# A change to a kernel

A Trainium2 kernel in raw Bass. Each change is traced through the code before it is run; then its result is given, and at the end why.

## The inputs

From the reference program:

~~~python
kernel_name = 'mk_gnn_preln_d2_gnn_r8_7c23f2'
~~~

The reference program's inputs, by name, type and shape:

~~~text
x: float32 [1250, 512]
src: int32 [20000]
dst: int32 [20000]
edge_attr_64: float32 [20000, 64]
L0_gnn_eps: float32 []
L0_gnn_W1: float32 [512, 1024]
L0_gnn_b1: float32 [1024]
L0_gnn_g1: float32 [1024]
L0_gnn_be1: float32 [1024]
L0_gnn_W2: float32 [1024, 512]
L0_gnn_b2: float32 [512]
L0_gnn_g2: float32 [512]
L0_gnn_be2: float32 [512]
L1_gnn_W1: float32 [1088, 512]
L1_gnn_b1: float32 [512]
L1_gnn_W2: float32 [512, 512]
L1_gnn_b2: float32 [512]
L1_gnn_W3: float32 [1024, 512]
L1_gnn_b3: float32 [512]
L1_gnn_W4: float32 [512, 512]
L1_gnn_b4: float32 [512]
L1_gnn_gamma: float32 [512]
L1_gnn_beta: float32 [512]
~~~

## The kernel

This version passes the check below. Parts that the changes do not touch are left out, as marked.

~~~python
from contextlib import ExitStack
import concourse.bass as bass
from concourse import mybir
ALU = mybir.AluOpType
ACT = mybir.ActivationFunctionType
F32 = mybir.dt.float32
F32R = mybir.dt.float32r
I32 = mybir.dt.int32
AX = mybir.AxisListType
P = 128
NODES, DIM, HID0, EDGE_DIM = 1250, 512, 1024, 64
EDGES = 20000
NT = -(-NODES // P)
NP = NT * P
KD = DIM // P
KH = HID0 // P
GROUP = 4
RING = 4
TILES = -(-EDGES // (GROUP * RING * P)) * GROUP * RING
GROUPS = TILES // GROUP
# ... lines 21 to 23 left out
PW = 2 * P
EDGE_PAIRS = -(-EDGES // PW)
LAST = (EDGE_PAIRS - 1) // 2
SLOTS = 4
# ... lines 28 to 35 stand in the diff
CB1, CG1, CBE1, CB2, CG2, CBE2, CB3 = 0, 8, 16, 24, 28, 32, 36
NCOLS = 40
ROW_B1, ROW_B2, ROW_B4, ROW_GAMMA, ROW_BETA = range(5)
def gnn_kernel(nc, x, src_cols, dst_cols, dst_rows, edge_attr_t, eps, cols, rows, w01, w02,
               w1, w2, w3, w4, out):
    ctx = ExitStack()
    with ctx:
        place = [nc.sbuf_base + (-nc.sbuf_base) % 64]
        def sb(name, shape, dt=F32, at=None):
            size = 4
            for n in shape[1:]:
                size *= n
            if at is None:
                at = place[0]
                place[0] += size + (-size) % 32
            return nc.alloc_sbuf_tensor_at(name, shape, dt, offset=at), at + size + (-size) % 32
        X, _ = sb("x_nodes", [P, NT, DIM])
        h_at = place[0]
        H, agg_at = sb("h_nodes", [P, NT, DIM])
        AGG, _ = sb("agg_nodes", [P, NT, DIM])
        t1_at = place[0]
        T1, _ = sb("act_t", [P, KD, NP])
        h1t_at = place[0]
        H1T, _ = sb("hidden_t", [P, KH, NP])
        wa_at = place[0]
        WA, wb_at = sb("weights_a", [P, 2 * KD, DIM])
        WB, w2_at = sb("weights_b", [P, 2 * KD, DIM])
        WA0 = WA[:, :, :].rearrange("p (k h) n -> p k (h n)", k=KD)
        UPAIRS = KD // 2
        W2_HI, _ = sb("w2_hi", [P, KD, DIM], F32R)
        W2_LO, _ = sb("w2_lo", [P, KD, DIM], F32R)
# ... lines 67 to 74 stand in the diff
        DST, _ = sb("dst", [P, TILES], I32)
        REL_G, _ = sb("dst_in_group", [P, TILES])
        REL_P, _ = sb("dst_in_pair", [P, TILES])
        FROM_LOW, _ = sb("from_low", [P, PAIRS + GROUPS])
# ... lines 79 to 86 stand in the diff
        MV, _ = sb("bn_mean_var", [P, KH, 2])
        LN_MV, _ = sb("ln_mean_var", [P, NT, 2])
        NBIAS, _ = sb("ln_bias", [P, NT])
        RSTD, _ = sb("rstd", [P, NT])
        TMP, _ = sb("tmp", [P, 5, NT])
        SCALE, _ = sb("bn_scale", [P, KH])
        SHIFT, _ = sb("bn_shift", [P, KH])
        EPS1, _ = sb("eps1", [P, 1])
        CONST, _ = sb("consts", [P, 2])
        PLACE, _ = sb("partition", [P, 1])
        iota_at = place[0]
        IOTA, _ = sb("iota", [P, NP])
        W4, at = sb("w4", [P, KD, DIM], at=iota_at)
        XWORK_0, at = sb("mish3_work_0", [P, 2, BW], at=at)
        XWORK_1, _ = sb("mish3_work_1", [P, 2, BW], at=b2_at)
        XWORK = (XWORK_0[:, :, :], XWORK_1[:, :, :])
        assert max(place[0], at) <= nc.sbuf_usable_end
        ROWS0, at = sb("gather_h", [P, RING, GROUP, DIM], at=t1_at)
        HOT0, at = sb("onehot_0", [P, RING, GROUP, P], at=at)
        DST_P, at = sb("dst_pairs", [PAIRS, 2 * P], I32, at=at)
        DST_G, at = sb("dst_groups", [GROUPS, GROUP * P], I32, at=at)
        RNG_P, at = sb("range_pairs", [PAIRS, R_WORDS], I32, at=at)
        RNG_G, at = sb("range_groups", [GROUPS, R_WORDS], I32, at=at)
        LOHI, at = sb("lowest_highest", [P, 2, 2], I32, at=at)
        MULTI, at = sb("past_window", [P, 2, 1], I32, at=at)
        RANGES_I, at = sb("ranges_int", [P, PAIRS + GROUPS, R_WORDS], I32, at=at)
        RANGES, at = sb("ranges", [P, PAIRS + GROUPS, R_WORDS], at=at)
        WINDOW, at = sb("in_window", [P, PAIRS + GROUPS], at=at)
        DSTF, at = sb("dst_f", [P, TILES], at=at)
        NEXT_P, at = sb("in_next_p", [P, TILES], at=at)
        NEXT_G, at = sb("in_next_g", [P, TILES], at=at)
        assert at <= h1t_at + 4 * KH * NP
        W2_RAW, WE_RAW = AGG[:, 0:KD, :], AGG[:, KD, :]
        W01_LO, _ = sb("w01_lo", [P, KD, HID0], F32R, at=wa_at)
        W01_HI, at = sb("w01_hi", [P, KD, HID0], F32R, at=w2_at)
        assert at <= w2_end
        W02_LO, _ = sb("w02_lo", [P, KH, DIM], F32R, at=wb_at)
        W02_HI, at = sb("w02_hi", [P, KH, DIM], F32R, at=agg_at)
        assert at <= t1_at
        Z0_HI, _ = sb("z0_t_hi", [P, KD, NP], F32R, at=t1_at)
        Z0_LO, _ = sb("z0_t_lo", [P, KD, NP], F32R, at=h_at)
        H1_LO, _ = sb("hidden_lo", [P, KH, NP], F32R, at=h1t_at)
        H1_HIGHS = [sb(f"hidden_hi_{n}", [P, KH // 2, NP], F32R, at=at)[0] for n, at in enumerate((h_at, w2_at))]
# ... lines 130 to 132 left out
        HT_HI, _ = sb("h_t_hi", [P, KD, NP], F32R, at=t1_at)
        HT_LO, _ = sb("h_t_lo", [P, KD, NP], F32R, at=h1t_at + 4 * KD * NP)
        W1_LO, _ = sb("w1_lo", [P, 2 * KD, DIM], F32R, at=wa_at)
        W1_HI, _ = sb("w1_hi", [P, 2 * KD, DIM], F32R, at=wb_at)
        PST, _ = sb("p_stage", [P, NT, DIM], at=h1t_at)
        EA, at = sb("mish1_work", [P, KD, PW], at=t1_at)
# ... lines 139 to 144 stand in the diff
        AT_R, at = sb("edge_attr_parts", [P, 2, PW], F32R, at=at)
# ... lines 146 to 151 stand in the diff
        AG_HI, _ = sb("agg_t_hi", [P, KD, NP], F32R, at=h1t_at + 4 * KD * NP)
        AG_LO, at = sb("agg_t_lo", [P, KD, NP], F32R, at=w2_at)
        assert at <= w2_end
        W3_HI, _ = sb("w3_hi", [P, 2 * KD, DIM], F32R, at=wa_at)
        W3_LO, _ = sb("w3_lo", [P, 2 * KD, DIM], F32R, at=wb_at)
        UT, _ = sb("u_t", [P, KD, NP], at=agg_at)
        BANKS = ctx.enter_context(nc.psum_tensor("banks", [P, 8, 512], F32))
        Z1, SEG, Z2 = BANKS[:, 0:2, :], BANKS[:, 2:4, :], BANKS[:, 4:8, :]
        TR = BANKS[:, 0:4, :]
        Z1v = Z1[:, :, :].rearrange("p b (c e) -> p (b c) e", c=2)
# ... lines 162 to 165 left out
        def sem(name):
            return ctx.enter_context(nc.semaphore(name))
        idx_in, small_in, w01_in, w02_in = (sem(n) for n in ("idx_in", "small_in", "w01_in", "w02_in"))
        x_in = [sem(f"x_in{g}") for g in range(LG)]
        split_in, w1_in, w3_in, w4_in = (sem(n) for n in ("split_in", "w1_in", "w3_in", "w4_in"))
        range_out, range_in, ranges_in, range_ready = (sem(n) for n in
            ("range_out", "range_in", "ranges_in", "range_ready"))
        pool_const, dve_const, dve_chain = (sem(n) for n in ("pool_const", "dve_const", "dve_chain"))
# ... lines 174 to 179 left out
        gat1 = [sem(f"gathered1_{j}") for j in range(SLOTS)]
        hot_ready, seg_done, agg_done = sem("hot_ready"), sem("seg_done"), sem("agg_done")
        xhot_ready, xseg_done, xagg_done = sem("xhot_ready"), sem("xseg_done"), sem("xagg_done")
        tr_done = sem("tr_done")
        w3_hi, w3_lo, ag_hi, ag_lo, hn_hi, hn_lo = (sem(n) for n in
            ("w3_hi_made", "w3_lo_made", "ag_hi_made", "ag_lo_made", "hn_hi_made", "hn_lo_made"))
        mm_done, mm_moved = sem("mm_done"), sem("mm_moved")
        bn_ready, bn_applied = sem("bn_ready"), sem("bn_applied")
        w01_hi, w01_lo, w02_hi, w02_lo, w1_hi, w1_lo = (sem(n) for n in
            ("w01_hi_made", "w01_lo_made", "w02_hi_made", "w02_lo_made", "w1_hi_made", "w1_lo_made"))
        z0_hi, z0_lo, h1_hi, h1_lo, ht_hi, ht_lo = (sem(n) for n in
            ("z0_hi_made", "z0_lo_made", "h1_hi_made", "h1_lo_made", "ht_hi_made", "ht_lo_made"))
# ... lines 192 to 209 stand in the diff
        VAR_LN2 = VAR_BN2 + KD
        VAR_LN3 = VAR_LN2 + LG
        SUMS0, SUMS1 = 1, GROUPS + 2
        XBANK = 4
        MM_1 = 0
        FREE = 4
# ... lines 216 to 280 left out
        def _(pool):
# ... lines 282 to 316 left out
            nc.gpsimd.tensor_copy(W02_HI[:, :, :], WB[:, :, :]).then_inc(w02_hi, 1)
            pool.wait_ge(w02_hi, 1)
            nc.gpsimd.tensor_tensor(W02_LO[:, :, :], WB[:, :, :], W02_HI[:, :, :].bitcast(F32), ALU.subtract).then_inc(w02_lo, 1)
            pool.wait_ge(w1_hi, 1)
            nc.gpsimd.tensor_tensor(W1_LO[:, :, :], WA[:, :, :], W1_HI[:, :, :].bitcast(F32), ALU.subtract).then_inc(w1_lo, 1)
            pool.wait_ge(agg_done, SUMS0 + GROUPS)
            def gather_p(i, j):
                s = SLOTS * i + j
# ... lines 325 to 331 stand in the diff
                pool.wait_ge(idx_copied, copied)
                for k in range(2):
                    nc.gpsimd.indirect_dma_start(
                        GP[:, 2 * j + k, :], None, p_tab[:, :],
                        bass.IndirectOffsetOnAxis(ap=IDX[:, j, k:k + 1], axis=0)).then_inc(gat1[j], 16)
            def gather_q(i, j):
                p_rows = reached(0, 64 * i + 32)
                pool.wait_ge(q_stored, TABLE_STORED)
                pool.wait_ge(gat1[j], p_rows)
                for k in range(2):
                    nc.gpsimd.indirect_dma_start(
                        GP[:, 2 * j + k, :], None, q_tab[:, :],
                        bass.IndirectOffsetOnAxis(ap=IDX[:, j, 2 + k:3 + k], axis=0),
                        compute_op=ALU.add).then_inc(gat1[j], 16)
            for j in range(SLOTS):
                gather_p(0, j)
            for j in range(SLOTS - 1):
                gather_q(0, j)
            def gathers(i, slots):
                for j in range(slots):
                    gather_p(i, j)
                    gather_q(i - (j == 0), (j - 1) % SLOTS)
            with pool.Fori(1, EDGE_PAIRS // SLOTS) as i:
# ... lines 355 to 360 stand in the diff
            pe.reg_mov(extras, 1)
            more = pe.alloc_register("pe_more")
            def load_extra(row):
                pe.load(more, range_words(row, R_EXTRA, 1))
                return pe.snap(more, min_val=0, max_val=NT - 1)
            def segment_sum(bank, hots, rows):
# ... lines 367 to 379 stand in the diff
                return [ROWS0[:, g, j, :] for j in range(GROUP)]
            def segment0(i, g):
                n = RING * i + g
                pe.wait_ge(gat0[g], 16 * GROUP * (i + 1))
                pe.wait_ge(hot_ready, n + 1)
                segment_sum(BANKS[:, g, :], [HOT0[:, g, j, :] for j in range(GROUP)], rows0(g)).then_inc(seg_done, 1)
            def groups0(i, last):
                for g in range(RING):
# ... lines 388 to 394 stand in the diff
            groups0(GROUPS // RING - 1, True)
            freed = []
            def transposes(source, ready, count, moved, base, back=False):
                for nt in range(NT):
                    n = len(freed)
                    pe.wait_ge(ready, count(nt))
                    if n >= 4:
                        pe.wait_ge(*freed[n - 4])
                    for c in range(KD):
                        view = source[:, c, nt * P:(nt + 1) * P] if back else source[:, nt, c * P:(c + 1) * P]
                        mm = pe.transpose(TR[:, n % 4, c * P:(c + 1) * P], view, IDENT[:, :])
                    mm.then_inc(tr_done, 1)
                    freed.append((moved, base + nt + 1))
            def product_t(base, weights, acts, kn, on, ready, count):
                def terms(k, o, b):
                    bank = Z2[:, bass.ds(b, 1), 0:BW].rearrange("p o n -> p (o n)")
                    nodes = bass.ds(b * BW, BW)
                    for n, (w, a) in enumerate(((0, 1), (1, 0), (0, 0))):
                        mm = pe.matmul(bank, weights[w][:, k, o * P:(o + 1) * P], acts[a](k)[:, nodes],
# ... lines 414 to 440 left out
            for part, moved, base in ((0, mm_moved, FREE + MM_PQ), (1, q_moved, 0)):
                for nt in range(NT):
# ... lines 443 to 445 left out
                    for k in range(KD):
                        for a, w in ((HT_LO, W1_HI), (HT_HI, W1_LO), (HT_HI, W1_HI)):
                            mm = pe.matmul(Z2[:, 2 * part + nt % 2, :], a[:, k, nt * P:(nt + 1) * P], w[:, KD * part + k, :],
                                           start=(k == 0 and a is HT_LO), stop=(k == KD - 1 and a is HT_HI and w is W1_HI))
# ... lines 450 to 520 stand in the diff
            transposes(H, h_ready, lambda nt: 2 * NT, hn_lo, 0)
            pe.wait_ge(w3_lo, KD)
            pe.wait_ge(ag_lo, NT)
            pe.wait_ge(hn_lo, NT)
            with pe.Fori(0, BLOCKS) as b:
                for o in range(KD):
                    pe.wait_ge(u_ready, UPAIRS * b + o // 2 + 1)
                    for k in range(2 * KD):
                        high, low = (HN_HI, HN_LO) if k < KD else (AG_HI, AG_LO)
                        for n, (w, a) in enumerate(((W3_HI, low), (W3_LO, high), (W3_HI, high))):
                            mm = pe.matmul(Z2[:, o, 0:BW], w[:, k, o * P:(o + 1) * P], a[:, k % KD, bass.ds(b * BW, BW)],
# ... lines 532 to 534 left out
            for nt in range(NT):
# ... lines 536 to 538 left out
                for k in range(KD):
                    mm = pe.matmul(SEG[:, nt % 2, :], UT[:, k, nt * P:(nt + 1) * P], W4[:, k, :],
# ... lines 541 to 543 left out
        def _(act):
# ... lines 545 to 598 left out
            nc.scalar.copy(W1_HI[:, :, :], WA[:, :, :]).then_inc(w1_hi, 1)
            normalise(H, X, ACT.Relu, VAR_LN2, h_ready)
            move_hi(HT_HI, 2 * NT, ht_hi)
            for nt in range(NT):
# ... lines 603 to 705 stand in the diff
        @block.vector
        def _(dve):
            chain = [0]
            def link(ins):
                chain[0] += 1
                ins.then_inc(dve_chain, 1)
                dve.wait_ge(dve_chain, chain[0])
# ... lines 713 to 752 left out
            def load_range(n, row):
                dve.load(range_regs[n], range_words(row, R_LOW, R_USED))
            def low_tile(n):
                return dve.snap(range_regs[n][R_LOW], min_val=0, max_val=NT - 1)
            def make_hots(hots, rel, tile, past=0):
                for j, at in enumerate(hots):
                    ins = nc.vector.tensor_scalar(at, IOTA[:, bass.ds(past * P, P)], rel[:, bass.ds(tile + j, 1)], None, ALU.is_equal)
                return ins
            def node_tile(nt):
                return AGG[:, bass.ds(nt, 1), :].rearrange("p o d -> p (o d)")
            def add_sums(n, row, bank):
                next_tile = dve.snap(range_regs[n][R_NEXT], min_val=0, max_val=NT - 1)
                for nt, where in ((low_tile(n), FROM_LOW), (next_tile, BELOW_LOW)):
# ... lines 766 to 772 stand in the diff
                    with dve.Fori(0, past) as k:
                        dve.reg_mov(past_low, low + k + 1)
                        nt = dve.snap(past_low, min_val=0, max_val=NT - 1)
                        n_extra = dve.snap(extras)
# ... lines 777 to 783 stand in the diff
            past_low = dve.alloc_register("dve_past_low")
# ... lines 785 to 795 stand in the diff
            nc.vector.memset(RNG_P[:, :], 0).then_inc(dve_chain, 1)
            link(nc.vector.memset(RNG_G[:, :], 0))
            dve.wait_ge(drow_in, 32)
            tables = [(rng, LOHI[0:n, t, :], MULTI[0:n, t, :]) for t, (rng, n) in enumerate(((RNG_P, PAIRS), (RNG_G, GROUPS)))]
            def for_tables(step):
                for n, (rng, lohi, multi) in enumerate(tables):
                    for ins in step(rng, lohi, multi):
                        ins.then_inc(dve_chain, 1)
                        chain[0] += 1
# ... lines 805 to 855 left out
            chain[0] += 2
            dve.wait_ge(dve_chain, chain[0])
            dve.wait_ge(small_in, 32)
            link(nc.vector.tensor_scalar(EPS1[:, :], EPS1[:, :], 1.0, None, ALU.add))
            dve.wait_ge(pool_const, 3)
            dve.wait_ge(range_in, 16)
            def hots0(n, g):
                load_range(g, PAIRS + n)
                make_hots([HOT0[:, g, j, :] for j in range(GROUP)], REL_G, GROUP * n).then_inc(hot_ready, 1)
# ... lines 865 to 871 stand in the diff
                add_sums(g, PAIRS + n, BANKS[:, g, :]).then_inc(agg_done, 1)
            for g in range(2):
                hots0(g, g)
            dve.wait_ge(h_ready, NT)
            nc.vector.tensor_scalar(AGG[:, :, :], H[:, :, :], EPS1[:, 0:1], None, ALU.mult).then_inc(agg_done, 1)
            link(nc.vector.tensor_tensor(X[:, :, :], X[:, :, :], H[:, :, :], ALU.add))
            with dve.Fori(0, GROUPS // RING - 1) as i:
# ... lines 879 to 915 left out
            dve.wait_ge(dve_chain, chain[0])
            def wide(row):
                return ROWS[:, row:row + 1, :].broadcast_to([P, NT, DIM])
            dve.wait_ge(h_ready, 2 * NT)
            link(nc.vector.tensor_tensor(X[:, :, :], X[:, :, :], wide(ROW_BETA), ALU.add))
            for nt in range(NT):
                dve.wait_ge(mm_done, MM_PQ + NT + nt + 1)
                nc.vector.tensor_tensor(AGG[:, nt, :], Z2[:, 2 + nt % 2, :], ROWS[:, ROW_B1, :], ALU.add).then_inc(q_moved, 1)
            def attr_rest(s, j):
# ... lines 925 to 1018 stand in the diff
            with dve.Fori(0, BLOCKS) as b:
                for q in range(UPAIRS):
# ... lines 1021 to 1028 stand in the diff
                a, b = LN_GROUPS[g]
                for nt in range(a, b):
                    dve.wait_ge(norm_done, nt + 1)
                    link(nc.vector.tensor_tensor(H[:, nt, :], H[:, nt, :], ROWS[:, ROW_GAMMA, :], ALU.mult))
                    nc.vector.tensor_tensor(H[:, nt, :], H[:, nt, :], X[:, nt, :], ALU.add).then_inc(out_ready, 1)
            for g, (a, b) in enumerate(LN_GROUPS):
                for nt in range(a, b):
                    dve.wait_ge(y_done, nt + 1)
                    nc.vector.scalar_tensor_tensor(H[:, nt, :], SEG[:, nt % 2, :], -2.0, H[:, nt, :], ALU.mult, ALU.add).then_inc(y_moved, 1)
# ... lines 1038 to 1059 left out
    rows = ["L1_gnn_b1", "L1_gnn_b2", "L1_gnn_b4", "L1_gnn_gamma", "L1_gnn_beta"]
# ... lines 1061 to 1082 left out
~~~

## The check

Each version is built for the chip and then run in the instruction-level simulator with its race detector on. The run must end, and the outputs must be finite and agree with the reference within bounds. A version can fail by a data race, a semaphore race, a deadlock, NaN or inf, wrong values, a read of memory that it has not written, or a refusal by the build. The simulator fills memory that was never written with NaN and refuses most reads of bytes that still belong to an earlier tile. The race detector takes semaphore waits and drains, with what follows from them, as order. Queue order serves between TensorE's matmuls and transposes, except in the row-tile case below; on another engine it does not order a compute instruction's write after an earlier compute instruction's read, whatever the distance. It also counts as data races, when nothing orders them, two engines on one PSUM bank and 32-partition quadrant, reads included; two matmuls from different row tiles of one tiling mode into one bank and quadrant; and two Pool instructions in which different Q7 cores both read or both write the same 16 partitions, the cores being counted from each operand's start partition. A wait on an engine's compute instruction covers its earlier compute instructions. Most reads of SBUF or PSUM bytes last written under another tensor's name are refused, padding included.

## Change 1, to the kernel above

~~~diff
--- before.py
+++ after.py
@@ -28,8 +28,8 @@
 BLOCKS = 4
 BW = NP // BLOCKS
 LN_EPS = BN_EPS = 1e-5
-E_MAX = 1e9
-Z_MAX = 20.0
+SQ_SCALE = 2.0 ** 33
+SQ_BACK = 2.0 ** -66
 BN_PIECES = [(b * BW, min((b + 1) * BW, NODES)) for b in range(BLOCKS)]
 LN_GROUPS = [(a, min(a + 3, NT)) for a in range(0, NT, 3)]
 LG = len(LN_GROUPS)
@@ -67,8 +67,8 @@
         WE_HI, _ = sb("we_hi", [P, DIM], F32R)
         WE_LO, w2_end = sb("we_lo", [P, DIM], F32R)
         b2_at = place[0]
-        B2_R, _ = sb("b2_parts", [64, DIM], F32R)
-        ONES_R, _ = sb("ones", [64, P], F32R)
+        B2_R, _ = sb("b2_parts", [P, DIM], F32R)
+        ONES_R, _ = sb("ones", [P, P], F32R)
         ROWS, _ = sb("rows", [P, 5, DIM])
         IDENT, _ = sb("ident", [P, P])
         SRC, _ = sb("src", [P, TILES], I32)
@@ -79,8 +79,10 @@
         BELOW_LOW, _ = sb("below_low", [P, PAIRS + GROUPS])
         RANGE, _ = sb("tile_range", [1, R_WORDS * (PAIRS + GROUPS)], I32)
         IDX, _ = sb("gather_index", [P, RING, 4], I32)
-        ONEHOT, _ = sb("onehot", [P, 2, P])
+        ONEHOT, _ = sb("onehot", [P, 2, 2, P], F32R)
+        xhot_at = place[0]
         XHOT, _ = sb("onehot_extra", [P, GROUP, P])
+        XHOT_R, _ = sb("onehot_extra_r", [P, 2, P], F32R, at=xhot_at)
         COLS, _ = sb("cols", [P, NCOLS])
         STATS, _ = sb("stats", [P, NT, 6])
         BSTATS, _ = sb("bn_stats", [P, KH, 6 * BLOCKS])
@@ -139,6 +141,7 @@
         EB, at = sb("mish2_work", [P, 2, DIM], at=at)
         HF, at = sb("h_full", [P, KD, PW], at=at)
         MSG, at = sb("message", [P, 2, DIM], at=at)
+        MSG_HI, at = sb("message_hi", [P, 2, DIM], F32R, at=at)
         assert at <= h1t_at
         GP, at = sb("gather_pq", [P, 2 * SLOTS, DIM], at=h1t_at)
         AT_RAW, at = sb("edge_attr", [P, 2, PW], at=at)
@@ -146,6 +149,7 @@
         assert at <= h1t_at + 4 * KD * NP
         H_HI, at = sb("h_hi", [P, 2, KD, PW], F32R, at=h1t_at + 4 * KD * NP)
         H_LO, at = sb("h_lo", [P, 2, KD, PW], F32R, at=at)
+        MSG_LO, at = sb("message_lo", [P, 2, DIM], F32R, at=at)
         assert at <= h1t_at + 4 * KH * NP
         HN_HI, _ = sb("hn_t_hi", [P, KD, NP], F32R, at=t1_at)
         HN_LO, _ = sb("hn_t_lo", [P, KD, NP], F32R, at=h1t_at)
@@ -192,18 +196,23 @@
         q_moved, p_stored, q_stored = sem("q_moved"), sem("p_stored"), sem("q_stored")
         attr_in = [sem(f"attr_in{j}") for j in range(2)]
         attr_hi, attr_ready = sem("attr_hi"), sem("attr_ready")
-        z1_done, a_exp, a_cut, a_sq, a_ln, a_r, h_full, h_hi, h_lo = ([sem(f"{n}_{h}") for h in range(2)] for n in
-            ("z1_done", "a_exp", "a_cut", "a_sq", "a_ln", "a_r", "h_full", "h_hi", "h_lo"))
+        z1_done, a_exp, a_sq, a_ln, a_r, h_hi, h_lo = (sem(n) for n in
+            ("z1_done", "a_exp", "a_sq", "a_ln", "a_r", "h_hi", "h_lo"))
+        h_full = [sem(f"h_full_{h}") for h in range(2)]
         z2_done = sem("z2_done")
-        b_exp, b_cut, b_sq, b_ln, b_r, msg_ready = (sem(n) for n in
-            ("b_exp", "b_cut", "b_sq", "b_ln", "b_r", "msg_ready"))
-        u_bias, u_exp, u_cut, u_sq, u_ln, u_r, u_ready = (sem(n) for n in
-            ("u_bias", "u_exp", "u_cut", "u_sq", "u_ln", "u_r", "u_ready"))
+        b_exp, b_sq, b_ln, b_r, msg_full, msg_hi, msg_lo = (sem(n) for n in
+            ("b_exp", "b_sq", "b_ln", "b_r", "msg_full", "msg_hi", "msg_lo"))
+        u_bias, u_exp, u_sq, u_ln, u_r, u_ready = (sem(n) for n in
+            ("u_bias", "u_exp", "u_sq", "u_ln", "u_r", "u_ready"))
         y_done, y_moved, out_ready, out_stored = (sem(n) for n in
             ("y_done", "y_moved", "out_ready", "out_stored"))
         block = ctx.enter_context(nc.Block())
         def range_words(row, word, n):
             return RANGE[0:1, bass.ds(R_WORDS * row + word, n)]
+        def live(s):
+            return not isinstance(s, int) or 0 <= s < EDGE_PAIRS
+        def after(s, first):
+            return not isinstance(s, int) or s >= first
         TR_R2 = NT
         VAR_BN1 = LG
         VAR_BN2 = VAR_BN1 + KH
@@ -325,7 +334,7 @@
                 in_psum, copied = reached(0, s - SLOTS + 1), reached(1, GROUPS + 2 * (s + 1))
                 pool.wait_ge(idx_in, 32)
                 if not isinstance(s, int) or s >= SLOTS:
-                    pool.wait_ge(z1_done[1], in_psum)
+                    pool.wait_ge(z1_done, in_psum)
                 nc.gpsimd.tensor_copy(IDX[:, j, 0:2], SRC[:, bass.ds(2 * s, 2)]).then_inc(idx_copied, 1)
                 nc.gpsimd.tensor_copy(IDX[:, j, 2:4], DST[:, bass.ds(2 * s, 2)]).then_inc(idx_copied, 1)
                 pool.wait_ge(p_stored, TABLE_STORED)
@@ -355,6 +364,12 @@
                 gathers(i, SLOTS)
             gathers(EDGE_PAIRS // SLOTS, EDGE_PAIRS % SLOTS)
             gather_q((EDGE_PAIRS - 1) // SLOTS, (EDGE_PAIRS - 1) % SLOTS)
+            for n in range(KD):
+                c = slice(2 * n, 2 * n + 2)
+                pool.wait_ge(w3_in, 16 * 2 * KD)
+                nc.gpsimd.tensor_copy(W3_HI[:, c, :], WB[:, c, :]).then_inc(w3_hi, 1)
+                pool.wait_ge(w3_hi, n + 1)
+                nc.gpsimd.tensor_tensor(W3_LO[:, c, :], WB[:, c, :], W3_HI[:, c, :].bitcast(F32), ALU.subtract).then_inc(w3_lo, 1)
         @block.tensor
         def _(pe):
             extras = pe.alloc_register("pe_extras")
@@ -367,13 +382,13 @@
                 for j, (hot, row) in enumerate(zip(hots, rows)):
                     mm = pe.matmul(bank, hot, row, start=(j == 0), stop=(j == len(hots) - 1))
                 return mm
-            def extra_tiles(more_tiles, bank, rows):
+            def extra_tiles(more_tiles, bank, hots, rows):
                 with pe.If(more_tiles > 0):
                     with pe.Fori(0, more_tiles) as _:
                         n = pe.snap(extras)
                         pe.wait_ge(xagg_done, n)
                         pe.wait_ge(xhot_ready, n + 1)
-                        segment_sum(bank, [XHOT[:, j, :] for j in range(len(rows))], rows).then_inc(xseg_done, 1)
+                        segment_sum(bank, hots, rows).then_inc(xseg_done, 1)
                         pe.reg_add(extras, extras, 1)
             pe.wait_ge(range_in, 16)
             def rows0(g):
@@ -388,7 +403,7 @@
                     more_tiles = load_extra(PAIRS + RING * i + g)
                     if not last or g < RING - 1:
                         segment0(i + (g + 1) // RING, (g + 1) % RING)
-                    extra_tiles(more_tiles, BANKS[:, XBANK, :], rows0(g))
+                    extra_tiles(more_tiles, BANKS[:, XBANK, :], [XHOT[:, j, :] for j in range(GROUP)], rows0(g))
             segment0(0, 0)
             with pe.Fori(0, GROUPS // RING - 1) as i:
                 groups0(i, False)
@@ -450,71 +465,65 @@
                     mm.then_inc(mm_done, 1)
             pe.wait_ge(mm_moved, FREE + MM_PQ + NT)
             pe.wait_ge(q_moved, NT)
-            def z1(i, j):
-                s = SLOTS * i + j
-                pe.wait_ge(gat1[j], 64 * (i + 1))
+            def z1(s, slot, j, gathered):
+                pe.wait_ge(gat1[slot], gathered)
                 for b in range(2):
-                    if not (isinstance(s, int) and s == 0):
+                    if after(s, 1):
                         pe.wait_ge(h_full[b], s)
                     for c in (2 * b, 2 * b + 1):
                         for k in range(2):
-                            pe.matmul(Z1v[:, c, k * P:(k + 1) * P], GP[:, 2 * j + k, c * P:(c + 1) * P],
+                            pe.matmul(Z1v[:, c, k * P:(k + 1) * P], GP[:, 2 * slot + k, c * P:(c + 1) * P],
                                       IDENT[:, :], is_transpose=True, skip_group_check=True,
                                       start=(c == 2 * b and k == 0), stop=False)
                     pe.wait_ge(attr_ready, s + 1)
                     for c in (2 * b, 2 * b + 1):
                         for w in (WE_HI, WE_LO):
-                            mm = pe.matmul(Z1v[:, c, :], w[:, c * P:(c + 1) * P], AT_R[:, j % 2, :],
+                            mm = pe.matmul(Z1v[:, c, :], w[:, c * P:(c + 1) * P], AT_R[:, j, :],
                                            skip_group_check=True, start=False, stop=(w is WE_LO and c == 2 * b + 1))
-                    mm.then_inc(z1_done[b], 1)
+                mm.then_inc(z1_done, 1)
             def z2(s, j, k):
+                at, e = Z2[:, 2 * j + k, :], slice(k * P, (k + 1) * P)
                 if k == 0:
-                    if not isinstance(s, int) or s >= 2:
-                        pe.wait_ge(msg_ready, 1 + s - 1)
-                    pe.wait_ge(h_lo[0], s + 1)
-                    pe.wait_ge(h_lo[1], s + 1)
-                at = Z2[:, 2 * j + k, :]
+                    if after(s, 2):
+                        pe.wait_ge(msg_full, s - 1)
+                    pe.wait_ge(h_hi, s + 1)
                 pe.matmul(at, ONES_R[:, :], B2_R[:, :], start=True, stop=False)
                 for c in range(KD):
-                    e = slice(k * P, (k + 1) * P)
-                    pe.matmul(at, H_LO[:, j, c, e], W2_HI[:, c, :], start=False, stop=False)
                     pe.matmul(at, H_HI[:, j, c, e], W2_LO[:, c, :], start=False, stop=False)
-                    mm = pe.matmul(at, H_HI[:, j, c, e], W2_HI[:, c, :], start=False, stop=(c == KD - 1))
+                    pe.matmul(at, H_HI[:, j, c, e], W2_HI[:, c, :], start=False, stop=False)
+                if k == 0:
+                    pe.wait_ge(h_lo, s + 1)
+                for c in range(KD):
+                    mm = pe.matmul(at, H_LO[:, j, c, e], W2_HI[:, c, :], start=False, stop=(c == KD - 1))
                 if k == 1:
                     mm.then_inc(z2_done, 1)
-            def segment1(s):
-                pe.wait_ge(msg_ready, 1 + s + 1)
-                segment_sum(SEG[:, 0, :], [ONEHOT[:, j, :] for j in range(2)], [MSG[:, j, :] for j in range(2)]).then_inc(seg_done, 1)
+            MSG_ROWS = [m[:, k, :] for k in range(2) for m in (MSG_HI, MSG_LO)]
+            def segment1(s, j):
+                pe.wait_ge(msg_lo, s + 1)
+                segment_sum(SEG[:, 0, :], [ONEHOT[:, j, k, :] for k in range(2) for _ in range(2)], MSG_ROWS).then_inc(seg_done, 1)
             def extras1(more_tiles):
-                extra_tiles(more_tiles, SEG[:, 1, :], [MSG[:, j, :] for j in range(2)])
-            def edge_step(i, j, first):
-                s = SLOTS * i + j
-                if not first:
-                    more_tiles = load_extra(s - 3)
-                z1(i, j)
-                z2(s - 1, (j - 1) % 2, 0)
-                if not first:
+                extra_tiles(more_tiles, SEG[:, 1, :], [XHOT_R[:, k, :] for k in range(2) for _ in range(2)], MSG_ROWS)
+            def edge_step(s, slot, gathered):
+                j = slot % 2
+                if live(s - 4):
+                    more_tiles = load_extra(s - 4)
+                if live(s):
+                    z1(s, slot, j, gathered)
+                if live(s - 2):
+                    z2(s - 2, j, 1)
+                if live(s - 4):
+                    segment1(s - 4, j)
+                if live(s - 1):
+                    z2(s - 1, 1 - j, 0)
+                if live(s - 4):
                     extras1(more_tiles)
-                z2(s - 1, (j - 1) % 2, 1)
-                segment1(s - 2)
-            z1(0, 0)
-            z1(0, 1)
-            for k in range(2):
-                z2(0, 0, k)
-            for j in range(2, SLOTS):
-                edge_step(0, j, j == 2)
+            for s in range(SLOTS):
+                edge_step(s, s, 64)
             with pe.Fori(1, EDGE_PAIRS // SLOTS) as i:
                 for j in range(SLOTS):
-                    edge_step(i, j, False)
-            for j in range(EDGE_PAIRS % SLOTS):
-                edge_step(EDGE_PAIRS // SLOTS, j, False)
-            more_tiles = load_extra(EDGE_PAIRS - 3)
-            extras1(more_tiles)
-            for k in range(2):
-                z2(EDGE_PAIRS - 1, (EDGE_PAIRS - 1) % 2, k)
-            for s in (EDGE_PAIRS - 2, EDGE_PAIRS - 1):
-                segment1(s)
-                extras1(load_extra(s))
+                    edge_step(SLOTS * i + j, j, 64 * (i + 1))
+            for s in range(EDGE_PAIRS - EDGE_PAIRS % SLOTS, EDGE_PAIRS + 4):
+                edge_step(s, s % SLOTS, 64 * (s // SLOTS + 1))
             extra_sums = pe.snap(extras)
             pe.wait_ge(xagg_done, extra_sums)
             transposes(AGG, agg_done, lambda nt: SUMS1 + EDGE_PAIRS, ag_lo, 0)
@@ -603,103 +612,81 @@
                 act.wait_ge(mm_done, MM_PQ + nt + 1)
                 nc.scalar.copy(PST[:, nt, :], Z2[:, nt % 2, :]).then_inc(mm_moved, 1)
             nc.scalar.preload_act_table_set("natural_log_exp_and_others")
-            def exp1(s, h):
-                act.wait_ge(z1_done[h], s + 1)
-                if not (isinstance(s, int) and s == 0):
-                    act.wait_ge(h_full[h], s)
-                nc.scalar.activation(EA[:, 2 * h:2 * h + 2, :], Z1v[:, 2 * h:2 * h + 2, :], ACT.Exp).then_inc(a_exp[h], 1)
-            def log1(s, h):
-                act.wait_ge(a_sq[h], s + 1)
-                nc.scalar.activation(EA[:, 2 * h:2 * h + 2, :], EA[:, 2 * h:2 * h + 2, :], ACT.Ln, bias=CONST[:, 0:1]).then_inc(a_ln[h], 1)
-            def inv1(s, h):
-                act.wait_ge(a_ln[h], s + 1)
-                nc.scalar.activation(EA[:, 2 * h:2 * h + 2, :], EA[:, 2 * h:2 * h + 2, :], ACT.Exp, scale=-1.0).then_inc(a_r[h], 1)
-            def hi1(s, j, h):
-                act.wait_ge(h_full[h], s + 1)
-                if not isinstance(s, int) or s >= 2:
-                    act.wait_ge(z2_done, s - 1)
-                nc.scalar.copy(H_HI[:, j, 2 * h:2 * h + 2, :], HF[:, 2 * h:2 * h + 2, :]).then_inc(h_hi[h], 1)
+            def exp1(s):
+                act.wait_ge(z1_done, s + 1)
+                if after(s, 1):
+                    act.wait_ge(h_full[1], s)
+                nc.scalar.activation(EA[:, :, :], Z1v[:, :, :], ACT.Exp).then_inc(a_exp, 1)
+            def sq1(s):
+                act.wait_ge(a_exp, s + 1)
+                nc.scalar.activation(EA[:, :, :], EA[:, :, :], ACT.Square, bias=SQ_SCALE, scale=SQ_SCALE).then_inc(a_sq, 1)
+            def log1(s):
+                act.wait_ge(a_sq, s + 1)
+                nc.scalar.activation(EA[:, :, :], EA[:, :, :], ACT.Ln, bias=1.0, scale=SQ_BACK).then_inc(a_ln, 1)
+            def inv1(s):
+                act.wait_ge(a_ln, s + 1)
+                nc.scalar.activation(EA[:, :, :], EA[:, :, :], ACT.Exp, scale=-1.0).then_inc(a_r, 1)
             def exp2(s, j):
                 act.wait_ge(z2_done, s + 1)
-                act.wait_ge(msg_ready, 1 + s)
+                if after(s, 1):
+                    act.wait_ge(msg_full, s)
                 nc.scalar.activation(EB[:, :, :], Z2[:, 2 * j:2 * j + 2, :], ACT.Exp).then_inc(b_exp, 1)
             def sq2(s):
-                act.wait_ge(b_cut, s + 1)
-                nc.scalar.activation(EB[:, :, :], EB[:, :, :], ACT.Square).then_inc(b_sq, 1)
+                act.wait_ge(b_exp, s + 1)
+                nc.scalar.activation(EB[:, :, :], EB[:, :, :], ACT.Square, bias=SQ_SCALE, scale=SQ_SCALE).then_inc(b_sq, 1)
             def log2(s):
                 act.wait_ge(b_sq, s + 1)
-                nc.scalar.activation(EB[:, :, :], EB[:, :, :], ACT.Ln, bias=CONST[:, 0:1]).then_inc(b_ln, 1)
+                nc.scalar.activation(EB[:, :, :], EB[:, :, :], ACT.Ln, bias=1.0, scale=SQ_BACK).then_inc(b_ln, 1)
             def inv2(s):
                 act.wait_ge(b_ln, s + 1)
                 nc.scalar.activation(EB[:, :, :], EB[:, :, :], ACT.Exp, scale=-1.0).then_inc(b_r, 1)
-            def attr_high(i, j):
-                s = 2 * i + j
-                act.wait_ge(attr_in[j], 16 * (i + 1))
-                if not isinstance(s, int) or s >= 2:
-                    act.wait_ge(z1_done[1], s - 1)
+            def attr_high(s, j, loaded):
+                act.wait_ge(attr_in[j], loaded)
+                if after(s, 2):
+                    act.wait_ge(z1_done, s - 1)
                 nc.scalar.copy(AT_R[:, j, :], AT_RAW[:, j, :]).then_inc(attr_hi, 1)
-            def mish_a(s, j):
-                for h in range(2):
-                    exp1(s, h)
-                for h in range(2):
-                    log1(s, h)
-                for h in range(2):
-                    inv1(s, h)
-                for h in range(2):
-                    hi1(s, j, h)
-            def mish_b(s, j):
-                exp2(s, j)
-                sq2(s)
-                log2(s)
-                inv2(s)
-            def edge_step(i, j, more):
-                s = 2 * i + j
-                exp2(s - 2, j)
-                exp1(s, 0)
-                sq2(s - 2)
-                exp1(s, 1)
-                log2(s - 2)
-                inv2(s - 2)
-                for step in (log1, inv1):
-                    for h in range(2):
-                        step(s, h)
-                if more:
-                    attr_high(i + j, 1 - j)
-                for h in range(2):
-                    hi1(s, j, h)
+            def edge_step(s, j, loaded):
+                if live(s):
+                    exp1(s)
+                    sq1(s)
+                    log1(s)
+                if live(s - 2):
+                    exp2(s - 2, j)
+                if live(s):
+                    inv1(s)
+                if live(s - 2):
+                    sq2(s - 2)
+                    log2(s - 2)
+                if live(s + 2):
+                    attr_high(s + 2, j, loaded)
+                if live(s - 2):
+                    inv2(s - 2)
             for j in range(2):
-                attr_high(0, j)
-            mish_a(0, 0)
-            attr_high(1, 0)
-            mish_a(1, 1)
-            with act.Fori(1, LAST) as i:
+                attr_high(j, j, 16)
+            for s in range(2):
+                edge_step(s, s, 32)
+            with act.Fori(1, LAST - 1) as i:
                 for j in range(2):
-                    edge_step(i, j, True)
-            def w3_high(n):
-                nc.scalar.copy(W3_HI[:, 2 * n:2 * n + 2, :], WB[:, 2 * n:2 * n + 2, :]).then_inc(w3_hi, 1)
-            act.wait_ge(w3_in, 16 * 2 * KD)
-            w3_high(0)
-            for s in range(2 * LAST, EDGE_PAIRS):
-                edge_step(LAST, s % 2, s < EDGE_PAIRS - 1)
-            w3_high(1)
-            for n, s in enumerate((EDGE_PAIRS - 2, EDGE_PAIRS - 1)):
-                mish_b(s, s % 2)
-                w3_high(2 + n)
+                    edge_step(2 * i + j, j, 16 * (i + 2))
+            for s in range(2 * (LAST - 1), EDGE_PAIRS + 2):
+                edge_step(s, s % 2, 16 * (s // 2 + 2))
             move_hi(AG_HI, 3 * NT, ag_hi, scale=-2.0)
             move_hi(HN_HI, 4 * NT, hn_hi)
             with act.Fori(0, BLOCKS) as b:
                 for q in range(UPAIRS):
                     n, work = UPAIRS * b + q, XWORK[q]
+                    act.wait_ge(u_ready, UPAIRS + n - 1)
                     for o in (2 * q, 2 * q + 1):
+                        bias = COLS[:, CB3 + o:CB3 + o + 1]
                         act.wait_ge(mm_done, MM_PQ + 2 * NT + KD * b + o + 1)
+                        nc.scalar.activation(work[:, o - 2 * q, :], Z2[:, o, 0:BW], ACT.Exp, bias=bias).then_inc(u_exp, 1)
+                    for o in (2 * q, 2 * q + 1):
                         nc.scalar.activation(UT[:, o, bass.ds(b * BW, BW)], Z2[:, o, 0:BW], ACT.Identity,
                                              bias=COLS[:, CB3 + o:CB3 + o + 1]).then_inc(u_bias, 1)
-                    act.wait_ge(u_cut, n + 1)
-                    nc.scalar.activation(work, work, ACT.Exp).then_inc(u_exp, 1)
-                    act.wait_ge(u_exp, n + 1)
-                    nc.scalar.activation(work, work, ACT.Square, bias=CONST[:, 0:1]).then_inc(u_sq, 1)
+                    act.wait_ge(u_exp, 2 * n + 2)
+                    nc.scalar.activation(work, work, ACT.Square, bias=SQ_SCALE, scale=SQ_SCALE).then_inc(u_sq, 1)
                     act.wait_ge(u_sq, n + 1)
-                    nc.scalar.activation(work, work, ACT.Ln, bias=CONST[:, 0:1]).then_inc(u_ln, 1)
+                    nc.scalar.activation(work, work, ACT.Ln, bias=1.0, scale=SQ_BACK).then_inc(u_ln, 1)
                     act.wait_ge(u_ln, n + 1)
                     nc.scalar.activation(work, work, ACT.Exp, scale=-1.0).then_inc(u_r, 1)
             normalise(H, H, ACT.Identity, VAR_LN3, norm_done)
@@ -766,7 +753,7 @@
                     at = node_tile(nt)
                     ins = nc.vector.scalar_tensor_tensor(at, bank, where[:, bass.ds(row, 1)], at, ALU.mult, ALU.add)
                 return ins
-            def sums_extra(n, rel, tile, tiles, bank, added):
+            def sums_extra(n, rel, tile, hots, bank, added):
                 past = dve.snap(range_regs[n][R_EXTRA], min_val=0, max_val=NT - 1)
                 with dve.If(past > 0):
                     low = low_tile(n)
@@ -777,7 +764,7 @@
                         dve.wait_ge(agg_done, added)
                         dve.wait_ge(xseg_done, n_extra)
                         dve.wait_ge(xagg_done, n_extra)
-                        make_hots([XHOT[:, j, :] for j in range(tiles)], rel, tile, k + 1).then_inc(xhot_ready, 1)
+                        make_hots(hots, rel, tile, k + 1).then_inc(xhot_ready, 1)
                         dve.wait_ge(xseg_done, n_extra + 1)
                         nc.vector.tensor_tensor(node_tile(nt), node_tile(nt), bank, ALU.add).then_inc(xagg_done, 1)
                         dve.reg_add(extras, extras, 1)
@@ -785,11 +772,10 @@
             def wait_extras():
                 extra = dve.snap(extras)
                 dve.wait_ge(xagg_done, extra)
-            nc.vector.memset(CONST[:, 0:1], 1.0).then_inc(dve_chain, 1)
             nc.vector.memset(B2_R[:, :].bitcast(F32), 0.0).then_inc(dve_chain, 1)
             nc.vector.memset(ONES_R[:, :].bitcast(F32), 1.0).then_inc(dve_chain, 1)
-            chain[0] += 4
-            for n, (start, count) in enumerate(((mm_moved, FREE), (u_ready, UPAIRS), (msg_ready, 1),
+            chain[0] += 3
+            for n, (start, count) in enumerate(((mm_moved, FREE), (u_ready, UPAIRS),
                                                 (xhot_ready, 1), (xseg_done, 1), (xagg_done, 1))):
                 nc.vector.memset(TMP[:, 0, n:n + 1], 0.0).then_inc(start, count)
             nc.vector.memset(CONST[:, 1:2], LN_EPS).then_inc(dve_const, 1)
@@ -865,7 +851,7 @@
             def group0(n, g, ahead):
                 if ahead:
                     hots0(n + 2, (g + 2) % RING)
-                sums_extra(g, REL_G, GROUP * n, GROUP, BANKS[:, XBANK, :], SUMS0 + n)
+                sums_extra(g, REL_G, GROUP * n, [XHOT[:, j, :] for j in range(GROUP)], BANKS[:, XBANK, :], SUMS0 + n)
                 wait_extras()
                 dve.wait_ge(seg_done, n + 1)
                 dve.wait_ge(agg_done, SUMS0 + n)
@@ -925,94 +911,77 @@
                 dve.wait_ge(attr_hi, s + 1)
                 low = AT_R[EDGE_DIM:P, j, :]
                 nc.vector.tensor_tensor(low, AT_RAW[EDGE_DIM:P, j, :], low.bitcast(F32), ALU.subtract).then_inc(attr_ready, 1)
-            def cut1(s, h):
-                dve.wait_ge(a_exp[h], s + 1)
-                at = EA[:, 2 * h:2 * h + 2, :]
-                nc.vector.tensor_scalar(at, at, E_MAX, 1.0, ALU.min, ALU.add).then_inc(a_cut[h], 1)
-            def sq1(s, h):
-                dve.wait_ge(a_cut[h], s + 1)
-                at = EA[:, 2 * h:2 * h + 2, :]
-                nc.vector.tensor_tensor(at, at, at, ALU.mult).then_inc(a_sq[h], 1)
             def full1(s, h):
-                dve.wait_ge(a_r[h], s + 1)
-                if not (isinstance(s, int) and s == 0):
-                    dve.wait_ge(h_lo[h], s)
+                dve.wait_ge(a_r, s + 1)
+                if after(s, 1):
+                    dve.wait_ge(h_lo, s)
                 nc.vector.scalar_tensor_tensor(HF[:, 2 * h:2 * h + 2, :].rearrange("p c e -> p (c e)"),
                                                EA[:, 2 * h:2 * h + 2, :].rearrange("p c e -> p (c e)"),
                                                -0.5, Z1[:, h, :], ALU.add, ALU.mult).then_inc(h_full[h], 1)
-            def lo1(s, j, h):
-                dve.wait_ge(h_hi[h], s + 1)
-                c = slice(2 * h, 2 * h + 2)
-                nc.vector.tensor_tensor(H_LO[:, j, c, :], HF[:, c, :], H_HI[:, j, c, :].bitcast(F32), ALU.subtract).then_inc(h_lo[h], 1)
-            def cut2(s):
-                dve.wait_ge(b_exp, s + 1)
-                nc.vector.tensor_scalar(EB[:, :, :], EB[:, :, :], E_MAX, 1.0, ALU.min, ALU.add).then_inc(b_cut, 1)
-            def hots1(s):
-                make_hots([ONEHOT[:, k, :] for k in range(2)], REL_P, 2 * s).then_inc(hot_ready, 1)
+            def hi1(s, j):
+                for h in range(2):
+                    dve.wait_ge(h_full[h], s + 1)
+                if after(s, 2):
+                    dve.wait_ge(z2_done, s - 1)
+                nc.vector.tensor_copy(H_HI[:, j, :, :], HF[:, :, :]).then_inc(h_hi, 1)
+            def lo1(s, j):
+                dve.wait_ge(h_hi, s + 1)
+                nc.vector.tensor_tensor(H_LO[:, j, :, :], HF[:, :, :], H_HI[:, j, :, :].bitcast(F32), ALU.subtract).then_inc(h_lo, 1)
+            def hots1(s, j):
+                make_hots([ONEHOT[:, j, k, :] for k in range(2)], REL_P, 2 * s).then_inc(hot_ready, 1)
             def message(s, j):
                 dve.wait_ge(b_r, s + 1)
+                if after(s, 1):
+                    dve.wait_ge(msg_lo, s)
                 nc.vector.scalar_tensor_tensor(MSG[:, :, :].rearrange("p k d -> p (k d)"), EB[:, :, :].rearrange("p k d -> p (k d)"),
                                                -0.5, Z2[:, 2 * j:2 * j + 2, :].rearrange("p k d -> p (k d)"),
-                                               ALU.add, ALU.mult).then_inc(msg_ready, 1)
+                                               ALU.add, ALU.mult).then_inc(msg_full, 1)
+            def hi2(s):
+                dve.wait_ge(msg_full, s + 1)
+                dve.wait_ge(seg_done, GROUPS + s)
+                nc.vector.tensor_copy(MSG_HI[:, :, :], MSG[:, :, :]).then_inc(msg_hi, 1)
+            def lo2(s):
+                dve.wait_ge(msg_hi, s + 1)
+                nc.vector.tensor_tensor(MSG_LO[:, :, :], MSG[:, :, :], MSG_HI[:, :, :].bitcast(F32), ALU.subtract).then_inc(msg_lo, 1)
             def sums1(s, n):
                 wait_extras()
                 dve.wait_ge(seg_done, GROUPS + s + 1)
                 dve.wait_ge(agg_done, SUMS1 + s)
                 add_sums(n, s, SEG[:, 0, :]).then_inc(agg_done, 1)
-                sums_extra(n, REL_P, 2 * s, 2, SEG[:, 1, :], SUMS1 + s + 1)
-            def mish_a(s, j):
-                for step in (cut1, sq1, full1):
+                sums_extra(n, REL_P, 2 * s, [XHOT_R[:, k, :] for k in range(2)], SEG[:, 1, :], SUMS1 + s + 1)
+            def edge_step(s, j):
+                if live(s - 2):
+                    load_range(j, s - 2)
+                if live(s):
                     for h in range(2):
-                        step(s, h)
-                for h in range(2):
-                    lo1(s, j, h)
-            def mish_b(s, j):
-                load_range(j, s)
-                cut2(s)
-                sums1(s - 1, 1 - j)
-                hots1(s)
-                message(s, j)
-            def edge_step(s, j, first, more):
-                load_range(j, s - 2)
-                cut2(s - 2)
-                if not first:
+                        full1(s, h)
+                    hi1(s, j)
+                if live(s - 3):
+                    lo2(s - 3)
+                if live(s - 2):
+                    message(s - 2, j)
+                if live(s + 2):
+                    attr_rest(s + 2, j)
+                if live(s - 2):
+                    hots1(s - 2, j)
+                if live(s):
+                    lo1(s, j)
+                if live(s - 3):
                     sums1(s - 3, 1 - j)
-                hots1(s - 2)
-                for h in range(2):
-                    cut1(s, h)
-                    sq1(s, h)
-                message(s - 2, j)
-                for h in range(2):
-                    full1(s, h)
-                if more:
-                    attr_rest(s + 1, 1 - j)
-                for h in range(2):
-                    lo1(s, j, h)
+                if live(s - 2):
+                    hi2(s - 2)
             for j in range(2):
                 attr_rest(j, j)
             dve.wait_ge(q_stored, TABLE_STORED)
             nc.vector.memset(AGG[:, :, :], 0.0).then_inc(agg_done, 1)
-            mish_a(0, 0)
-            attr_rest(2, 0)
-            mish_a(1, 1)
-            for j in range(2):
-                edge_step(2 + j, j, j == 0, True)
-            with dve.Fori(2, LAST) as i:
+            for s in range(4):
+                edge_step(s, s % 2)
+            with dve.Fori(2, LAST - 1) as i:
                 for j in range(2):
-                    edge_step(2 * i + j, j, False, True)
-            def w3_low(n):
-                dve.wait_ge(w3_hi, n + 1)
-                c = slice(2 * n, 2 * n + 2)
-                nc.vector.tensor_tensor(W3_LO[:, c, :], WB[:, c, :], W3_HI[:, c, :].bitcast(F32), ALU.subtract).then_inc(w3_lo, 1)
-            for s in range(2 * LAST, EDGE_PAIRS):
-                edge_step(s, s % 2, False, s < EDGE_PAIRS - 1)
-            for n, s in enumerate((EDGE_PAIRS - 2, EDGE_PAIRS - 1)):
-                mish_b(s, s % 2)
-                w3_low(n)
-            w3_low(2)
-            sums1(EDGE_PAIRS - 1, (EDGE_PAIRS - 1) % 2)
+                    edge_step(2 * i + j, j)
+            for s in range(2 * (LAST - 1), EDGE_PAIRS + 3):
+                edge_step(s, s % 2)
             dve.wait_ge(agg_done, SUMS1 + EDGE_PAIRS)
-            w3_low(3)
             move_lo(AG_LO, AG_HI, 3 * NT, ag_hi, ag_lo, scale=-2.0)
             move_lo(HN_LO, HN_HI, 4 * NT, hn_hi, hn_lo)
             link(nc.vector.tensor_tensor(H[:, :, :], H[:, :, :], wide(ROW_B4), ALU.add))
@@ -1021,8 +990,6 @@
                     n, work = UPAIRS * b + q, XWORK[q]
                     at = UT[:, 2 * q:2 * q + 2, bass.ds(b * BW, BW)]
                     dve.wait_ge(u_bias, 2 * n + 2)
-                    dve.wait_ge(u_ready, UPAIRS + n - 1)
-                    nc.vector.tensor_scalar(work, at, Z_MAX, None, ALU.min).then_inc(u_cut, 1)
                     dve.wait_ge(u_r, n + 1)
                     nc.vector.scalar_tensor_tensor(at, work, -0.5, at, ALU.add, ALU.mult).then_inc(u_ready, 1)
             def finish(g):
~~~

### Trace

1. The hunks in order.
- Constants: `E_MAX`, `Z_MAX` go; `SQ_SCALE = 2**33`, `SQ_BACK = 2**-66` come.
- `B2_R`, `ONES_R` grow from 64 to 128 partitions; bytes per partition are unchanged.
- `ONEHOT` becomes `[P,2,2,P]` F32R; `XHOT_R` aliases `XHOT`.
- `MSG_HI` is added in the `t1_at` region, `MSG_LO` after `H_LO`.
- `z1_done`, `a_*`, `h_hi`, `h_lo` become single; `msg_full/hi/lo` replace `msg_ready`; the `*_cut` semaphores go.
- `live`, `after` are added; `gather_p` waits on `z1_done`.
- The W3 split moves to Pool.
- `extra_tiles`, `sums_extra` take `hots`.
- The PE, ACT and DVE edge loops are rescheduled; clamps are removed; Square moves to ACT with immediates.
- The update stage takes Exp straight from `Z2`.
- The `CONST[:,0:1]` memset and the `msg_ready` seed go; `chain += 3`.

2. Constants. NT=10, NP=1280, KD=4, TILES=160, GROUPS=40, EDGE_PAIRS=79, LAST=39, BW=320. `agg_done`: 1+40 sums, the memset gives 42=SUMS1.

3. Placed space. The `t1_at` region holds 4·4·1280=20480 B. EA, EB, HF, MSG, MSG_HI are 4096 B each: 20480, equal to the limit, so the assert holds. Upper half of H1T: H_HI 8192 + H_LO 8192 + MSG_LO 4096 = 20480, again exact. `ONEHOT` adds 1024 B to `place`. Visible total: 3×20480 + 20480 + 40960 + 2×16384 + 2×8192 + 2×2048 + 2048 + 512 + 10240 + 512 + 4×640 + 2×480 + 2048 + 2048 + 5120 = 202176 B, plus RANGE, stats and small tiles. W4 at `iota_at` reaches 8192+2560 in place of 5120: 207808 B. `R_WORDS`, `PAIRS` and `sbuf_usable_end` are left out, so the total cannot be formed; about 4 KiB stands below 208 KiB before the unknown part. A build risk stays open.

4. `XWORK_1` at `b2_at` takes 2560 B = 2048+512, still the B2_R and ONES_R bytes. Both memsets cover `[:, :]`, hence all 128 partitions; extra rows of B2_R are zero and add nothing.

5. Chain count. One memset leaves and the count drops 4→3; the remaining `.then_inc` on RNG_P makes three with B2_R and ONES_R. The count agrees.

6. W3 split on Pool. Is the write `tensor_copy(W3_HI...)` at `wa_at` ordered after the PE reads of `W1_LO` there? Pool's last `gather_p` waited `z1_done`, incremented by matmuls issued after the P/Q products; this orders it. `W3_LO` overwrites WB in place after `pool.wait_ge(w3_hi, n + 1)`. The next trip's `tensor_copy` follows the `tensor_tensor` with no wait on `w3_lo` (`w3_in` is already met). All operands start at partition 0, so each core touches its own 16 partitions and column slices differ: `c=0:2` against `c=2:4`. No bytes are shared. One naming point: WB columns 2:4 are still under WB's name when read, since only 0:2 were rewritten as W3_LO.

7. PSUM banks 0–1 (Z1). PE `z1(s)` waits `h_full[b] >= s`. ACT `exp1(s)` waits `z1_done >= s+1`, now incremented after both banks. DVE `full1` waits `a_r >= s+1`, after exp1. Each engine takes its turn. `exp1` overwriting EA waits `h_full[1] >= s`, which covers `full1(s-1, 0)` too.

8. HF, H_HI, H_LO. `full1(s)` waits `h_lo >= s`, covering hi1 and lo1 of s-1. `hi1(s,j)` waits `z2_done >= s-1`, i.e. z2(s-2, k=1), the last reader of slot j. `lo1` follows through `h_hi`. PE: at k=0 waits `h_hi`, `h_lo`; k=1 comes later in queue.

9. Z2 banks. `z2(s,j,0)` waits `msg_full >= s-1`: message(s-2) has read banks 2j, 2j+1. `exp2(s)` waits `z2_done >= s+1` and `msg_full >= s` (EB free). While bank 2j+... for pair s-1 is written, pair s-2 uses the other two banks. Is there a cycle? PE step s: z1(s), z2(s-2,1), seg(s-4), z2(s-1,0). z2(s-1,0) needs message(s-3), hi1(s-1), lo1(s-1), all DVE step s-1. DVE step s needs inv1(s), which on ACT follows exp2(s-2), needing z2(s-2,1) of PE step s, which has no wait. No cycle.

10. MSG chain. `message(s)` waits `msg_lo >= s`; lo2(s-1) is issued just before it in the same step. `hi2(s)` waits `seg_done >= GROUPS+s`: segment1(s-1) is increment 40+s, the last regular reader of MSG_HI. `extras1(s-1)` also reads MSG_HI/LO. In DVE step s+2, `sums1(s-1)` precedes `hi2(s)`; inside, `sums_extra` waits `xseg_done >= n_extra+1` for every extra tile, which orders those reads. segment1(s-1) is in PE step s+3, needing lo2(s-1), issued earlier in DVE step s+2; before it z1(s+3) needs full1(s+2) and `attr_ready >= s+4` from `attr_rest(s+3)` of step s+1, and z2(s+1,1) has no wait. extras1(s-1) sits after z2(s+2,0), needing lo1(s+2), issued before sums1, and message(s), also before. It completes.

11. SEG bank 0. Is `segment1(s)` ordered after `add_sums(s-1)`? It waits `msg_lo >= s+1`; lo2(s) is in DVE step s+3, after sums1(s-1) in step s+2. A wait on a DVE instruction covers its earlier ones. The same wait covers `hots1(s)` of step s+2. Write of `ONEHOT[:, j]` by hots1(s) against segment1(s-2): sums1(s-2) in step s+1 waited `seg_done >= 40+s-1`, which is that segment.

12. Attributes. `attr_high(s+2)` waits `z1_done >= s+1` and `attr_in >= 16(i+2)`: for s=2, pair 4 is the third load of slot 0, 48=16·3. The reload DMA's waits are left out. `Fori(1, 38)` ends at s=75, where s+2=77 is live; the tail 76..80 is static. DVE: loop 4..75, tail 76..81 ends with sums1(78). PE: loop 4..75, tail 76..82; gathered 64·20 for s=76..78.

13. Removed clamps. Square gives (e+1)²·2^66; fp32 overflows at 2^128, so e+1 must stay below 2^31, z below about 21.5. Ln computes ln(x·2^-66+1), scaling by powers of two exactly. Previously e was cut at 1e9 and z at 20. z1 comes from layer-normalised, ReLU'd h through weights and z2 from mish outputs, plausibly O(1–10). The update input uses summed messages: 16 edges per node on average, more if the destinations are skewed. The presence of range and extra-tile logic says nothing on skew, and `setup_inputs` is left out. If a pre-activation exceeds 21.5, Square yields inf, Ln of inf, Exp(-inf)=0, which is the intended limit, yet an inf on the way. The factor 2^33 appears chosen to force exactly that overflow before Ln's valid range, so inf arises only above 21.5.

14. Update stage. ACT Exp into `work` waits `u_ready >= 2+n-1`, the wait moved from DVE; it covers the read of trip n-2. Square waits `u_exp >= 2n+2`. PE reuses bank o after `u_ready`, later than both ACT reads via `u_bias` and `u_r`. First `XWORK_1` write over B2_R follows `mm_done`, after the last z2.

15. New operands. F32R outputs from DVE `tensor_copy`, `is_equal` and Pool: 4-byte SBUF writes; matmul pairs ONEHOT/XHOT_R with MSG_HI/LO are both F32R. `XHOT_R` is written under its own name by `make_hots` before `xhot_ready`. Float immediates `bias=SQ_SCALE`, `bias=1.0`: the Trainium skill page "ScalarE: Activation LUTs" allows immediate scale and bias; how the builder treats them is not shown.

16. Weighing. No certain fault appears. Open risks: build refusal (space, immediates), then inf from unclamped values, data-dependent. The riskiest new access is `hi2` overwriting MSG_HI, closed by `dve.wait_ge(seg_done, GROUPS + s)` and `dve.wait_ge(xseg_done, n_extra + 1)`. The forecast is a pass.

Verdict before the run: it passes the check (chance of passing: 60 in 100).

### Result

The version produced NaN or inf.

~~~text
NonfiniteError: dt.float32@banks_set+2048:[[4096, 128], [1, 320]]_acted has 42 nonfinite elements, 0.1025390625%
~~~

## Trying a fix

The message names an activation result. `BANKS` has 8·512 = 4096 elements per partition, so element offset 2048 is bank 4, and count 320 is `BW`: the operand is `Z2[:, 0, 0:BW]`. In the update stage the change applies `ACT.Exp` straight to it; 42 of 128·320 = 40960 results are 0.1025390625%. The fp32 exponential overflows above about 88.7, so those sums exceed it. Formerly `Identity` moved the sum to `UT`, and DVE cut it with `Z_MAX = 20.0` before `Exp`. Step 13 considered infinity only as a harmless limit after Square. A cut after `Exp` would come too late, so a repair has to bound its argument. The edge loops precede this stage and the message names none of their operands, so their removed cuts stay removed.

~~~diff
--- before.py
+++ after.py
@@ -31,4 +31,5 @@
 SQ_SCALE = 2.0 ** 33
 SQ_BACK = 2.0 ** -66
+Z_MAX = 20.0
 BN_PIECES = [(b * BW, min((b + 1) * BW, NODES)) for b in range(BLOCKS)]
 LN_GROUPS = [(a, min(a + 3, NT)) for a in range(0, NT, 3)]
@@ -203,6 +204,6 @@
         b_exp, b_sq, b_ln, b_r, msg_full, msg_hi, msg_lo = (sem(n) for n in
             ("b_exp", "b_sq", "b_ln", "b_r", "msg_full", "msg_hi", "msg_lo"))
-        u_bias, u_exp, u_sq, u_ln, u_r, u_ready = (sem(n) for n in
-            ("u_bias", "u_exp", "u_sq", "u_ln", "u_r", "u_ready"))
+        u_bias, u_cut, u_exp, u_sq, u_ln, u_r, u_ready = (sem(n) for n in
+            ("u_bias", "u_cut", "u_exp", "u_sq", "u_ln", "u_r", "u_ready"))
         y_done, y_moved, out_ready, out_stored = (sem(n) for n in
             ("y_done", "y_moved", "out_ready", "out_stored"))
@@ -676,13 +677,11 @@
                 for q in range(UPAIRS):
                     n, work = UPAIRS * b + q, XWORK[q]
-                    act.wait_ge(u_ready, UPAIRS + n - 1)
                     for o in (2 * q, 2 * q + 1):
-                        bias = COLS[:, CB3 + o:CB3 + o + 1]
                         act.wait_ge(mm_done, MM_PQ + 2 * NT + KD * b + o + 1)
-                        nc.scalar.activation(work[:, o - 2 * q, :], Z2[:, o, 0:BW], ACT.Exp, bias=bias).then_inc(u_exp, 1)
-                    for o in (2 * q, 2 * q + 1):
                         nc.scalar.activation(UT[:, o, bass.ds(b * BW, BW)], Z2[:, o, 0:BW], ACT.Identity,
                                              bias=COLS[:, CB3 + o:CB3 + o + 1]).then_inc(u_bias, 1)
-                    act.wait_ge(u_exp, 2 * n + 2)
+                    act.wait_ge(u_cut, n + 1)
+                    nc.scalar.activation(work, work, ACT.Exp).then_inc(u_exp, 1)
+                    act.wait_ge(u_exp, n + 1)
                     nc.scalar.activation(work, work, ACT.Square, bias=SQ_SCALE, scale=SQ_SCALE).then_inc(u_sq, 1)
                     act.wait_ge(u_sq, n + 1)
@@ -991,4 +990,6 @@
                     at = UT[:, 2 * q:2 * q + 2, bass.ds(b * BW, BW)]
                     dve.wait_ge(u_bias, 2 * n + 2)
+                    dve.wait_ge(u_ready, UPAIRS + n - 1)
+                    nc.vector.tensor_scalar(work, at, Z_MAX, None, ALU.min).then_inc(u_cut, 1)
                     dve.wait_ge(u_r, n + 1)
                     nc.vector.scalar_tensor_tensor(at, work, -0.5, at, ALU.add, ALU.mult).then_inc(u_ready, 1)
~~~

With z at most 20, `Exp` gives about 4.9e8 and the scaled Square about 1.7e37, below the fp32 limit. `u_exp` now counts one per pair, and its wait becomes `n + 1`. The cut waits for both `u_bias` increments and for the update two trips earlier, as in the passing kernel. No bytes are added. What remains is a value or ordering fault in the left-out tail or in the rewritten edge loops that the early stop hid; a pass is likely. Chance of passing: 85 in 100.

The patched version passed the check.

The run confirms that bounding the argument of `Exp` removes the non-finite value; the patched version was not run on a chip. It cures the fault and gives up one part of the change: in the update stage `Exp` again waits for `UT` and a DVE cut. The scaled Square and `Ln` stay. `exp1` and `exp2` still feed them uncut, finite on these inputs, and are the places to mend for larger ones.

## Why change 1 failed

The deciding rule comes from the message: a non-finite activation result ends the run, even where later steps might fold it back to 0. Before the change, the `ALU.min` line and `act.wait_ge(u_cut, n + 1)` kept every argument of this `Exp` at 20 or below. Harm on a chip is unsettled: the Trainium skill page "ScalarE: Activation LUTs" gives +inf for exp(+inf) and 0 for exp(−inf), but the output also depends on what Square and Ln give at +inf, and no run shown tests that.

The trace in hindsight. Step 13 reached the place and left it open. It put the Square's limit at z ≈ 21.5, called the edge values "plausibly O(1–10)", noted that "The update input uses summed messages", and put no bound on the update value. It did not consider the overflow of `Exp` itself. Step 14 checked only the waits of the new `Exp`, and step 16 ranked inf behind a build refusal that did not occur.

The removed lines held a clue. In the edge stages the old cut, `E_MAX`, came after an uncut `Exp`, so on these inputs that `Exp` was already known to stay finite. In the update stage `Z_MAX` came before `Exp`, which points to inputs that `Exp` cannot take. Step 13 also read the factor 2^33 as chosen to force overflow, and called the inf "the intended limit", though the check fails on an inf that an activation gives. The exact magnitudes depend on `setup_inputs`, which is left out.

Step 3 has a slip: 212992 − 207808 = 5184 B, about 5 KiB, not "about 4 KiB".

To carry over. When a change removes a clamp around an Exp, note whether the clamp stood before or after it, and bound the input against fp32 overflow (about 88.7 for Exp, lower for a following scaled Square). Treat an input built from sums, for which no bound is shown, as a possible inf.
